# A change to a kernel

A Trainium2 kernel in raw Bass. Each change is traced through the code before it is run; then its result is given, and at the end why.

## The inputs

From the reference program:

~~~python
kernel_name = 'mk_conv_preact_d2_conv_nchw16_35c695'
~~~

The reference program's inputs, by name, type and shape:

~~~text
x: float32 [8, 16, 512, 512]
L0_conv_w_fft_real: float32 [16, 16, 3, 3, 3]
L0_conv_w_fft_imag: float32 [16, 16, 3, 3, 3]
L0_conv_rot_w: float32 [3, 16]
L0_conv_rot_b: float32 [3]
L0_conv_bn_gamma: float32 [3]
L0_conv_bn_beta: float32 [3]
L1_conv_weight: float32 [16, 16, 3, 3]
~~~

## The kernel

This version passes the check below. Parts that the changes do not touch are left out, as marked.

~~~python
import math
from contextlib import ExitStack
import concourse.bass as bass
from concourse import mybir
F32 = mybir.dt.float32
F16 = mybir.dt.float16
BF16 = mybir.dt.bfloat16
I32 = mybir.dt.int32
ALU = mybir.AluOpType
ACT = mybir.ActivationFunctionType
AX = mybir.AxisListType
B, C, H, W = 8, 16, 512, 512
P = 128
NPIX = H * W
GROUP = 2
K3 = 27
PITCH = W // 2 + 1
TROWS = H // 4 + 1
FOUT = TROWS * PITCH
FIN = (TROWS + 1) * PITCH + 1
BANK = 512
CB = 2
CH = CB * BANK
NFULL = FOUT // CH
NCH = NFULL + 1
TAIL = FOUT - NFULL * CH
EDGE = TAIL + PITCH + 2
ROWS_CH = 4
ALL = B * NCH
PASSES = [(whl, xhl, dj) for whl, xhl in ((0, 0), (1, 0), (0, 1)) for dj in range(2)]
NX = 4
NO = 3
AHEAD = 4
LAG = NCH + 2
RING = NCH + 4
RCOLS = RING * CH
NXT = PITCH + 3
SLOTS = 4
TRAIL = 9
GN_EPS, BN_EPS = 1e-5, 1e-5
YS = 16.0
WS = 64.0
X1S = YS * WS
HS = 4.0
VALID = NPIX // 8
TAIL0 = NFULL - 3
PARTS = [(0, 10), (10, 20), (20, TAIL0)]
def by_act(b, n):
    return n < TAIL0 and (n % 3 != 0 if b == 0 else 0 < n < 3)
def dve_chunks(b, lo, hi):
    return [n for n in range(lo, hi) if not by_act(b, n)]
def act_chunks(b):
    return [n for n in range(TAIL0) if by_act(b, n)]
PART_AT = CB * 6 * max(len(dve_chunks(b, 0, TAIL0)) for b in range(2))
TAIL_AT = PART_AT + 3 * (len(PARTS) + 1)
STATS = TAIL_AT + CB * 6 * (NFULL - TAIL0) + 6
NACT = max(len(act_chunks(b)) for b in range(2))
PXP = NPIX // P
ACHUNK = 2048
NACH = PXP * C // ACHUNK
ASLOTS = 8
AROUND = 4
ABLK = ACHUNK // P
AS = 2.0 ** -8
_COLS = [("gm", 128), ("id0", 256), ("id1", 256), ("pmask", 2), ("row0", 1), ("rown", 1)]
_FIRST = [("mask_g", 128), ("fold", 16), ("rep", 128), ("pair", 16), ("id16", 16),
          ("ones", 128), ("u", 9), ("v", 9), ("trig", 4), ("quarter", 1), ("image", 8)]
def places(table):
    at, found = 0, {}
    for name, width in table:
        found[name] = (at, at + width)
        at += width
    return found, at
COL, NCONST = places(_COLS)
FCOL, NFIRST = places(_FIRST)
JOBS = []
# ... lines 77 to 84 left out
def l1_chunk(h):
    k = h % NCH
    return NFULL if k == 0 else k - 1
def conv_program(nc, x_pix, x_tiles, wf, rotw, small, w1band, consts, firsts, out):
    ctx = ExitStack()
    with ctx:
        def sb(name, shape, dt=F32):
            return ctx.enter_context(nc.sbuf_tensor(name, shape, dt))
        def sem(name):
            return ctx.enter_context(nc.semaphore(name))
        big = sb("x1", [P, RCOLS])
        x1 = big[:, :].bitcast(F16).rearrange("p (f n) -> p f n", f=2)
# ... lines 97 to 101 left out
        cst = sb("cst", [P, NCONST])
        w32 = sb("w32", [P, 256])
        w132 = sb("w132", [P, 256])
# ... lines 105 to 112 left out
        chl = sb("chl", [P, 2], F16)
        smallp = sb("smallp", [P, 9])
        rw = sb("rw", [C, 3])
        ps = ctx.enter_context(nc.psum_tensor("ps", [P, 8, BANK], F32))
        psf = ps[:, :, :].rearrange("p a b -> p (a b)")
        taps = nc.dram_tensor("taps_scratch", [B, C, 5, 5, C], F32).ap()
        at_ = [0]
        def early(width, parts=P):
            a = at_[0]
            at_[0] = a + width
            return big[0:parts, a:a + width]
        apix = early(ASLOTS * ACHUNK).rearrange("p (s n) -> p s n", s=ASLOTS)
        gmask = early(B * P).rearrange("p (b q) -> p b q", b=B)
        colsum, gcol, gtmp = early(B), early(1), early(P)
        gram = early(B * C, C).rearrange("p (b c) -> p b c", b=B)
        zpad = early(400)
        tapsb = early(256, 9 * B)
        TAPS_AT = at_[0]
        early(at_[0] % 2)
        alo = early(AROUND * ACHUNK // 2).bitcast(BF16).rearrange("p (s k c) -> p s k c", s=AROUND, k=ABLK)
        ahi = early(AROUND * ABLK * (P + 2) // 2).bitcast(F16).rearrange("p (s k c) -> p s k c", s=AROUND, k=ABLK)
        first = early(NFIRST)
        zerof = early(P + 1)
        wfs = early(256, 2 * K3)
        zt, zu = early(9 * B, 2 * K3), early(9 * B, 2 * K3)
        zc = early(384)
        assert at_[0] <= RCOLS
        TAPS_SLOT = min((TAPS_AT - 256) // (CH // 2), RING - 1)
        def c(name, parts=P):
            if name in COL:
                a, z = COL[name]
                return cst[0:parts, a:z]
            a, z = FCOL[name]
            return first[0:parts, a:z]
        const_in = sem("const_in")
        a_in = [sem(f"a_in{s}") for s in range(ASLOTS)]
        a_gram = sem("a_gram")
        a_hi = sem("a_hi")
        a_lo = sem("a_lo")
        a_zero = sem("a_zero")
        a_part = sem("a_part")
        a_mask = sem("a_mask")
        zpe = sem("zpe")
        zve = sem("zve")
        zac = sem("zac")
        zdma = sem("zdma")
        taps_rest = sem("taps_rest")
        x_in = [sem(f"x_in{s}") for s in range(NX)]
        w_in = sem("w_in")
        w_soft = sem("w_soft")
        pad_done = sem("pad_done")
# ... lines 164 to 169 left out
        hi1_ready = sem("hi1_ready")
        lo1_done = sem("lo1_done")
# ... lines 172 to 183 left out
        passed = sem("passed")
        def hold(eng, signal, value):
            eng.wait_ge(signal, value)
            eng.sem_inc(passed, 1)
        block = ctx.enter_context(nc.Block())
        stat = {name: sm[:, k:k + 1] for k, name in enumerate(
            ("A1", "V1", "fA", "E1", "kp", "d", "u", "spare", "A", "Q", "M", "neg", "v", "half", "seed", "y", "h", "cc",
             "alpha", "S", "SS"))}
        def taps_out(eng, b, signal):
            for row in range(3):
                eng.dma_start(taps[b, :, 1 + row, 1:4, :].rearrange("c q o -> q c o"),
                              tapsb[9 * b + 3 * row:9 * b + 3 * row + 3, :].rearrange("q (c o) -> q c o", c=C)
                              ).then_inc(signal, 16)
        def load_weights(eng, b, groups, signal):
            for half, r in groups:
                for ci in range(2):
                    g = ((half * 2 + r) * 2 + ci) * C
                    for rows, m in (((r, 4), 0),) if half == 0 else (((2 + r, 2), 0), ((r, 2), 128)):
                        eng.dma_start(w32[g:g + C, m:m + 64 * rows[1]].rearrange("c (a m) -> c a m", m=64),
                                      taps[b, :, rows[0]:rows[0] + rows[1], ci:ci + 4, :].rearrange(
                                          "c a q o -> c a (q o)")).then_inc(signal, 16)
        def reads(n):
            return CH if n < NFULL else TAIL + 1
        def writes(n):
            return CH if n < NFULL else TAIL
        def banks_of(n):
            return (reads(n) + BANK - 1) // BANK
        def psum_of(job, width):
            at_ = (job % SLOTS) * CH
            return psf[:, at_:at_ + width]
        def x1_slot(g):
            return (g % RING) * CH
        @block.sync
        def _(sp):
            for dst, src in ((cst[:, :], consts), (first, firsts), (rw[:, :], rotw), (smallp[:, :], small),
                             (wfs, wf), (w132[:, :], w1band)):
                sp.dma_start(dst, src).then_inc(const_in, 16)
            with sp.Fori(0, B) as b:
                with sp.Fori(0, NACH // ASLOTS) as jj:
                    for s in range(ASLOTS):
                        k = b * NACH + jj * ASLOTS + s
                        hold(sp, a_lo, k + 1)
                        sp.dma_start(apix[:, s, :], x_pix[b, :, bass.ds((jj * ASLOTS + s) * ACHUNK, ACHUNK)]
                                     ).then_inc(a_in[s], 16)
            def load_x(g):
                b, n = divmod(g, NCH)
                if g >= NX:
                    sp.wait_ge(lo0_ready, g - NX + 1)
                sp.dma_start(xin[:, g % NX, 0:writes(n)], x_tiles[b, :, n * CH:n * CH + writes(n)]
                             ).then_inc(x_in[g % NX], 16)
            for g in range(NX):
                load_x(g)
            hold(sp, zve, Z_ZPAD)
            sp.dma_start(taps.rearrange("b c p q o -> (b c) (p q o)"), zpad).then_inc(zdma, 16)
            hold(sp, zdma, 16)
            hold(sp, zve, Z_TAPS)
            taps_out(sp, 0, zdma)
            hold(sp, zdma, 16 * 4)
            load_weights(sp, 0, ((1, 0), (1, 1)), w_in)
            def store(h):
                b, n = h // NCH, l1_chunk(h)
                sp.wait_ge(o_done, h + 1)
                sp.dma_start(out[b, :, n * CH:n * CH + writes(n)], outb[:, h % NO, 0:writes(n)]
                             ).then_inc(out_done[h % NO], 16)
            for g in range(NX, 2 * NX):
                load_x(g)
            for g in range(ALL + LAG):
                b, n = divmod(g, NCH)
                if g + 2 * NX < ALL:
                    load_x(g + 2 * NX)
                if n == 8 and b < B - 1:
                    sp.wait_ge(w0_ready, b + 1)
                    sp.wait_ge(taps_rest, 16 * 3 * (B - 1))
                    load_weights(sp, b + 1, ((0, 0), (0, 1), (1, 0), (1, 1)), w_in)
                if g >= LAG:
                    store(g - LAG)
            for s in range(NO):
                sp.wait_ge(out_done[s], 16 * ((ALL - s + NO - 1) // NO))
        @block.tensor
        def _(pe):
            pe.sem_inc(a_gram, AROUND)
            pe.wait_ge(a_zero, 1)
            with pe.Fori(0, B // 2) as bb:
                for h in range(2):
                    b = bb * 2 + h
                    accs = [ps[:, 2 * part + h, 0:P + 1] for part in range(2)]
                    pe.wait_ge(a_mask, b + 1)
                    for acc in accs:
                        nc.tensor.matmul(acc, zerof[:, 0:P], zerof[:, 0:P + 1], start=True, stop=False)
                    with pe.Fori(0, NACH // ASLOTS) as jj:
                        for s in range(ASLOTS):
                            pe.wait_ge(a_lo, b * NACH + jj * ASLOTS + s + 1 + ASLOTS)
                            for q in range(ABLK):
                                rhs = ahi[:, s % AROUND, q, 0:P + 1]
                                nc.tensor.matmul(accs[0], ahi[:, s % AROUND, q, 0:P], rhs, start=False, stop=False)
                                mm = nc.tensor.matmul(accs[1], alo[:, s % AROUND, q, :], rhs, start=False, stop=False)
                            mm.then_inc(a_gram, 1)
                    for acc in accs:
                        mm = nc.tensor.matmul(acc, zerof[:, 0:P], zerof[:, 0:P + 1], start=False, stop=True)
                    mm.then_inc(zpe, 1)
            def mm(out_, lhs, rhs, last=True):
                m = nc.tensor.matmul(out_, lhs, rhs, start=True, stop=True)
                if last:
                    m.then_inc(zpe, 1)
            pe.wait_ge(const_in, 16 * 6)
            pe.wait_ge(zve, Z_SUMS)
            for h in range(2):
                mm(ps[0:C, 2 + h, 0:512], c("fold"), gmask[:, 4 * h:4 * h + 4, :].rearrange("p b q -> p (b q)"), False)
            mm(ps[0:C, 4, 0:B], c("fold"), colsum)
            pe.wait_ge(zve, Z_MOM)
            mm(ps[0:C, 4, 16:32], c("pair", C), zc[0:C, 0:16])
            pe.wait_ge(zve, Z_WA)
            for b in range(B):
                mm(ps[0:C, 4, 64 + 3 * b:67 + 3 * b], gram[:, b, :], zc[0:C, 72 + 3 * b:75 + 3 * b], b == B - 1)
            pe.wait_ge(zve, Z_FORMS)
            mm(ps[:, 5, 0:72], c("ones", C), zc[0:C, 96:168], False)
            mm(ps[:, 5, 128:160], c("rep", C), zc[0:C, 320:352])
            pe.wait_ge(zve, Z_T)
            mm(ps[0:9 * B, 6, 0:256], zt, wfs)
            pe.wait_ge(zve, Z_MOST)
            mm(ps[0:C, 7, 0:B], zc[0:9 * B, 352:368], c("image", 9 * B))
            pe.wait_ge(zve, Z_BOUND)
            mm(ps[:, 7, 16:24], c("ones", C), zc[0:C, 368:376])
            def quarter(layer, i, n, job, k, half, kind, q, first, last):
                whl, xhl, dj = PASSES[k]
                rows = slice(64 * half, 64 * half + 64)
# ... lines 310 to 326 left out
            def chunk_of(job):
                layer, i = JOBS[job]
                return i % NCH if layer == 0 else l1_chunk(i)
            def ready(job):
                layer, i = JOBS[job]
                b, k = divmod(i, NCH)
                if layer == 0:
                    pe.wait_ge(lo0_ready, i + 1 if k == NFULL else i + 2)
                    if k == 0:
                        pe.wait_ge(w0_ready, b + 1)
                elif k == 0:
                    pe.wait_ge(wrapped, b + 1)
                    pe.wait_ge(l1_ready, b + 1)
                if job >= SLOTS:
                    layer, i = JOBS[job - SLOTS]
                    if layer == 0:
                        pe.wait_ge(lo1_done, i + 1)
                        if i % NCH == NFULL:
                            pe.wait_ge(st_read, i // NCH + 1)
                    else:
                        pe.wait_ge(o_done, i + 1)
            pe.wait_ge(zve, Z_S)
            banks = [(job, q) for job in range(len(JOBS)) for q in range(banks_of(chunk_of(job)))]
            means = {JOB0[b * NCH + NFULL] + 3: b for b in range(B)}
            for at_ in range(len(banks) * len(PASSES) + TRAIL):
                for half in range(2):
# ... lines 353 to 358 left out
                    if half == 0 and k == 0:
                        if q == 0:
                            ready(job)
                        if ends and job in means:
                            b = means[job]
                            pe.wait_ge(st_in, b + 1)
                            nc.tensor.matmul(ps[:, CB * ((job - 3) % SLOTS) + 1, 0:2], c("gm"), sm[:, 8:10],
                                             start=True, stop=True).then_inc(st_pe, 1)
                    if half == 1 and k == 0:
                        pe.wait_ge(lower_done, turn + 1)
                    for kind in range(2):
                        done = quarter(layer, i, chunk_of(job), job, k, half, kind, q, half == 0 and k == 0,
                                       half == 1 and k == len(PASSES) - 1)
                    if k == len(PASSES) - 1 and half == 0:
                        done.then_inc(lower_done, 1)
                    if k == len(PASSES) - 1 and half == 1 and ends:
                        done.then_inc(pe_done, 1)
        @block.scalar
        def _(act):
            with act.Fori(0, B) as b:
                with act.Fori(0, NACH // ASLOTS) as jj:
                    for s in range(ASLOTS):
                        act.wait_ge(a_in[s], 16 * (b * (NACH // ASLOTS) + jj + 1))
                        act.wait_ge(a_gram, b * NACH + jj * ASLOTS + s + 1)
                        nc.scalar.activation(ahi[:, s % AROUND, :, 0:P], apix[:, s, :].rearrange("p (k c) -> p k c", c=P),
                                             ACT.Identity, scale=AS).then_inc(a_hi, 1)
            act.wait_ge(zve, Z_VAR)
            nc.scalar.activation(zc[0:C, 48:64], zc[0:C, 32:48], ACT.Sqrt).then_inc(zac, 1)
            act.wait_ge(zve, Z_BNVAR)
            nc.scalar.activation(zc[:, 176:179], zc[:, 172:175], ACT.Sqrt).then_inc(zac, 1)
            act.wait_ge(zve, Z_ANGLE)
            nc.scalar.activation(zc[:, 232:240], zc[:, 224:232], ACT.Tanh, bias=zc[:, 188:189]).then_inc(zac, 1)
            act.wait_ge(zac, 3)
            nc.scalar.activation(zc[:, 248:256], zc[:, 232:240], ACT.Sin, bias=c("quarter"), scale=math.pi / 4
                                 ).then_inc(zac, 1)
            act.wait_ge(zac, 4)
            trig = c("trig", 2 * K3)
            for k in range(2):
                nc.scalar.activation(zc[0:2 * K3, 256 + 8 * k:264 + 8 * k], zc[0:2 * K3, 248:256], ACT.Sin,
                                     bias=trig[:, 2 * k + 1:2 * k + 2], scale=trig[:, 2 * k:2 * k + 1]).then_inc(zac, 1)
            def hi0(g):
                b, n = divmod(g, NCH)
                w = CH if n < NFULL else EDGE
                act.wait_ge(pad_done, g + 1)
                if g >= NX:
                    act.wait_ge(pe_done, JOB0[g - NX] + 1)
                nc.scalar.activation(nat[:, 0, (g % NX) * CH:(g % NX) * CH + w], xin[:, g % NX, 0:w], ACT.Identity,
                                     scale=gnp[:, 1, b:b + 1]).then_inc(hi0_ready, 1)
            def hi1(g):
                b, n = divmod(g, NCH)
                at_ = x1_slot(g)
                if g == TAPS_SLOT:
                    act.wait_ge(taps_rest, 16 * 3 * (B - 1))
                act.wait_ge(summed, g + 1)
                if by_act(b, n):
                    k = act_chunks(b).index(n)
                    nc.scalar.activation(x1[:, 0, at_:at_ + CH], psum_of(JOB0[g], CH), ACT.Identity,
                                         scale=gnp[:, 5, b:b + 1], accum_out=act_sum[:, 0, k:k + 1])
                    nc.scalar.activation(x1[:, 1, at_:at_ + CH].bitcast(BF16), psum_of(JOB0[g], CH), ACT.Square,
                                         scale=gnp[:, 5, b:b + 1], accum_out=act_sum[:, 1, k:k + 1]
                                         ).then_inc(hi1_ready, 1)
                    return
                nc.scalar.activation(x1[:, 0, at_:at_ + writes(n)], psum_of(JOB0[g], writes(n)), ACT.Identity,
                                     scale=gnp[:, 5, b:b + 1]).then_inc(hi1_ready, 1)
            def finish(h):
                b, n = h // NCH, l1_chunk(h)
                if h % NCH == 0:
                    act.wait_ge(bias_ready, b + 1)
                if h >= NO:
                    act.wait_ge(out_done[h % NO], 16 * (h // NO))
                act.wait_ge(pe_done, JOB1[h] + 1)
                nc.scalar.activation(outb[:, h % NO, 0:writes(n)], psum_of(JOB1[h], writes(n)), ACT.Identity,
                                     bias=bias[:, b % 2:b % 2 + 1], scale=1.0 / (HS * X1S)).then_inc(o_done, 1)
            for g in range(NX):
                hi0(g)
            for g in range(ALL + LAG):
                early = g < ALL and g >= NCH and by_act(*divmod(g, NCH))
                if early:
                    hi1(g)
                if g + NX < ALL:
                    hi0(g + NX)
                if g < ALL and not early:
                    hi1(g)
                if g >= LAG:
                    finish(g - LAG)
        @block.gpsimd
        def _(pool):
            G = nc.gpsimd
            steps = [0]
            def link(ins):
                ins.then_inc(pool_step, 1)
                steps[0] += 1
                pool.wait_ge(pool_step, steps[0])
            def meet(views):
                for a, z in views:
                    last = G.tensor_tensor(z, a, z, ALU.add)
                link(last)
                for a, z in views:
                    last = G.tensor_copy(a, z)
                link(last)
            def column_ends(b, lo, hi):
                base = b * NCH * CH
                t = lo
                while t < hi:
                    lap = [(base + t * PITCH + s) // RCOLS for s in (0, PITCH - 1)]
                    z = t + 1
                    while z < hi and [(base + z * PITCH + s) // RCOLS for s in (0, PITCH - 1)] == lap:
                        z += 1
                    a, e = [(base + t * PITCH + s) % RCOLS for s in (0, PITCH - 1)]
                    span = (z - t - 1) * PITCH + 1
                    meet([(x1[:, part, a:a + span:PITCH], x1[:, part, e:e + span:PITCH]) for part in range(2)])
                    t = z
            def row_ends(b):
                base = b * NCH * CH
                done = 0
                while done < PITCH:
                    a, z = ((base + t * PITCH + done) % RCOLS for t in (0, TROWS - 1))
                    w = min(PITCH - done, RCOLS - a, RCOLS - z)
                    meet([(x1[:, part, a:a + w], x1[:, part, z:z + w]) for part in range(2)])
                    done += w
            pool.wait_ge(zve, Z_TAPS)
            pool.wait_ge(zdma, 16 * 4)
            load_weights(pool, 0, ((0, 0), (0, 1)), w_soft)
            for b in range(1, B):
                taps_out(pool, b, taps_rest)
            for b in range(B):
# ... lines 485 to 499 left out
                link(G.tensor_tensor(chl[:, 1:2], stat["cc"], chl[:, 0:1], ALU.subtract))
                at_ = x1_slot(b * NCH + NFULL)
                for part in range(2):
                    last = G.tensor_copy(x1[:, part, at_ + TAIL:at_ + EDGE],
                                         chl[:, part:part + 1].to_broadcast([P, EDGE - TAIL]))
                last.then_inc(wrapped, 1)
        @block.vector
        def _(ve):
            V = nc.vector
            ve.sem_inc(a_lo, ASLOTS)
            ve.sem_inc(a_mask, 2)
            V.memset(ahi[:, :, :, P:P + 1], 1.0)
            V.memset(zerof, 0.0).then_inc(a_zero, 1)
            ve.wait_ge(const_in, 16 * 6)
            with ve.Fori(0, B // 2) as bb:
                for h in range(2):
                    b = bb * 2 + h
                    with ve.Fori(0, NACH // ASLOTS) as jj:
                        for s in range(ASLOTS):
                            ve.wait_ge(a_hi, b * NACH + jj * ASLOTS + s + 1)
                            V.scalar_tensor_tensor(alo[:, s % AROUND, :, :], apix[:, s, :].rearrange("p (k c) -> p k c", c=P),
                                                   AS, ahi[:, s % AROUND, :, 0:P], ALU.mult, ALU.subtract).then_inc(a_lo, 1)
                    ve.wait_ge(zpe, b + 1)
                    V.tensor_copy(gtmp, ps[:, h, 0:P]).then_inc(a_part, 1)
                    V.tensor_copy(gcol[:, 0:1], ps[:, h, P:P + 1]).then_inc(a_part, 1)
                    ve.wait_ge(a_part, 3 * b + 2)
                    V.scalar_tensor_tensor(gtmp, ps[:, 2 + h, 0:P], 2.0, gtmp, ALU.mult, ALU.add).then_inc(a_part, 1)
                    V.tensor_tensor(colsum[:, bass.ds(b, 1)], ps[:, 2 + h, P:P + 1], gcol[:, 0:1], ALU.add)
                    hold(ve, a_part, 3 * b + 3)
                    V.tensor_tensor(gmask[:, bass.ds(b, 1), :].rearrange("p b q -> p (b q)"), gtmp,
                                    c("mask_g"), ALU.mult).then_inc(a_mask, 1)
            steps = [0]
            def post(ins):
                ins.then_inc(dve_step, 1)
                steps[0] += 1
                return steps[0]
            def after(step):
                ve.wait_ge(dve_step, step)
            def pad(g):
                b, n = divmod(g, NCH)
                mean = gnp[:, 0, b:b + 1]
                slot = xin[:, g % NX, :]
                ve.wait_ge(x_in[g % NX], 16 * (g // NX + 1))
                if n == 0:
                    V.tensor_copy(slot[:, 0:PITCH], mean.to_broadcast([P, PITCH]))
# ... lines 545 to 548 left out
                else:
                    lo, rows = ROWS_CH * n, ROWS_CH
                V.tensor_copy(slot[:, lo:lo + (rows - 1) * PITCH + 1:PITCH], mean.to_broadcast([P, rows])
                              ).then_inc(pad_done, 1)
            def lo0(g):
                b, n = divmod(g, NCH)
                w = CH if n < NFULL else EDGE
                a = (g % NX) * CH
                ve.wait_ge(hi0_ready, g + 1)
                ins = V.scalar_tensor_tensor(nat[:, 1, a:a + w], xin[:, g % NX, 0:w], gnp[:, 1, b:b + 1],
                                             nat[:, 0, a:a + w], ALU.mult, ALU.subtract)
                if g % NX == 0:
                    after(post(ins))
                    ins = V.tensor_copy(nat[:, :, NX * CH:NX * CH + NXT], nat[:, :, 0:NXT])
                ins.then_inc(lo0_ready, 1)
            count = [0]
            def go(ins):
                count[0] += 1
                ins.then_inc(zve, 1)
                return count[0]
            def need(step):
                ve.wait_ge(zve, step)
            def link(ins):
                need(go(ins))
                return count[0]
            pe_steps = [B]
            act_steps = [0]
            def after_pe():
                pe_steps[0] += 1
                ve.wait_ge(zpe, pe_steps[0])
            def after_act(times=1):
                act_steps[0] += times
                ve.wait_ge(zac, act_steps[0])
            def at(k, n):
                assert k == n, (k, n)
            link(V.memset(zpad, 0.0))
            ve.wait_ge(a_mask, B + 2)
            at(link(V.tensor_scalar(colsum, colsum, AS, None, ALU.mult)), Z_SUMS)
            after_pe()
            for hh in range(2):
                n = go(V.tensor_reduce(gram[:, 4 * hh:4 * hh + 4, :],
                                       ps[0:C, 2 + hh, :].rearrange("p (b k c) -> p b c k", b=4, k=8),
                                       AX.X, ALU.add))
            go(V.tensor_copy(zc[0:C, 0:8], ps[0:C, 4, 0:8]))
            need(n)
            diag = wtmp[0:C, 0:B * C].rearrange("p (b c) -> p b c", b=B)
            link(V.tensor_tensor(diag, gram, c("id16", C).unsqueeze(1).to_broadcast([C, B, C]), ALU.mult))
            at(link(V.tensor_reduce(zc[0:C, 8:16], diag, AX.X, ALU.add)), Z_MOM)
            after_pe()
            gmean, scale0, self0, conv0 = (zc[0:C, 320 + 8 * k:328 + 8 * k] for k in range(4))
            both, roots, tmp2, invs = zc[0:C, 32:48], zc[0:C, 48:64], zc[0:C, 304:320], zc[0:C, 16:32]
            var, square, tmp = both[:, 0:8], both[:, 8:16], tmp2[:, 0:8]
            n = go(V.tensor_copy(gmean, ps[0:C, 4, 16:24]))
            go(V.tensor_scalar(square, ps[0:C, 4, 24:32], GN_EPS, None, ALU.add))
            need(n)
            link(V.tensor_tensor(tmp, gmean, gmean, ALU.mult))
            at(link(V.scalar_tensor_tensor(var, ps[0:C, 4, 24:32], GN_EPS, tmp, ALU.add, ALU.subtract)), Z_VAR)
            def newton(inv, std, var, tmp):
                link(V.reciprocal(inv, std))
                link(V.tensor_tensor(tmp, inv, inv, ALU.mult))
                link(V.scalar_tensor_tensor(tmp, tmp, -0.5, var, ALU.mult, ALU.mult))
                link(V.scalar_tensor_tensor(inv, tmp, 1.5, inv, ALU.add, ALU.mult))
# ... lines 611 to 613 left out
            def by_form(a):
                return a.unsqueeze(2).to_broadcast([C, B, 3])
# ... lines 616 to 634 left out
            def bo(a):
                return a.rearrange("p (b o) -> p b o", o=3)
            def ob(a):
                return a.rearrange("p (b o) -> p o b", o=3)
            def by_b(a):
                return a.unsqueeze(1).to_broadcast([P, B, 3])
# ... lines 641 to 664 left out
            def by_image(a):
                return a.unsqueeze(2).to_broadcast([n2, B, 9])
            def by_tap(a):
                return a.unsqueeze(1).to_broadcast([n2, B, 9])
# ... lines 669 to 685 left out
            def lo1(g):
                b, n = divmod(g, NCH)
                at_ = x1_slot(g)
                ve.wait_ge(hi1_ready, g + 1)
                V.scalar_tensor_tensor(x1[:, 1, at_:at_ + writes(n)], psum_of(JOB0[g], writes(n)), gnp[:, 5, b:b + 1],
                                       x1[:, 0, at_:at_ + writes(n)], ALU.mult, ALU.subtract).then_inc(lo1_done, 1)
            def by_columns(job, lo, rows):
                pairs = bass.AP(tensor=psf.tensor, offset=(job % SLOTS) * CH + lo, ap=[psf.ap[0], [PITCH, rows], [1, 2]])
                return post(V.tensor_tensor(pairs, pairs, c("pmask").unsqueeze(1).to_broadcast([P, rows, 2]), ALU.mult))
            def one_column(job, at_, side):
                one = psum_of(job, CH)[:, at_:at_ + 1]
                return post(V.tensor_tensor(one, one, c("pmask")[:, side:side + 1], ALU.mult))
            def mask(g):
                n, job = g % NCH, JOB0[g]
                ve.wait_ge(pe_done, job + 1)
                if n == 0:
                    row = psum_of(job, CH)[:, 0:PITCH]
# ... lines 703 to 711 left out
            def sums(g):
                b, n = divmod(g, NCH)
                if by_act(b, n):
                    ve.sem_inc(summed, 1)
                    return
                acc = psum_of(JOB0[g], CH)
                for k in range((writes(n) + BANK - 1) // BANK):
                    at_ = (TAIL_AT + (n - TAIL0) * CB * 6 if n >= TAIL0 else len(dve_chunks(b, 0, n)) * CB * 6) + 6 * k
                    ins = V.bn_stats(stats[:, at_:at_ + 6], acc[:, k * BANK:min((k + 1) * BANK, writes(n))])
                ins.then_inc(summed, 1)
            def high(dst, src, kind):
                return V.tensor_copy(dst[:, 0, kind].rearrange("p d (a m) -> p a d m", a=2),
                                     src[:, 128 * kind:128 * kind + 128].rearrange("p (a d m) -> p a d m", a=2, d=2))
            def low(dst, src, kind):
                hi, lo = [dst[:, part, kind].rearrange("p d (a m) -> p a d m", a=2) for part in range(2)]
                return V.tensor_tensor(lo, src[:, 128 * kind:128 * kind + 128].rearrange(
                    "p (a d m) -> p a d m", a=2, d=2), hi, ALU.subtract)
            def weights0(b, part):
                if part == 0:
                    ve.wait_ge(w_in, 16 * (12 * b + 8))
                    if b == 0:
                        ve.wait_ge(w_soft, 16 * 4)
                    after(post(V.tensor_scalar(wtmp[:, :], w32[:, :], gnp[:, 3, b:b + 1], None, ALU.mult)))
                elif part == 1:
                    after(post(V.scalar_tensor_tensor(wtmp[:, :], c("id0"), gnp[:, 2, b:b + 1], wtmp[:, :],
                                                      ALU.mult, ALU.add)))
                elif part == 2:
                    high(wc0[:, b % 2], wtmp, 0)
                    after(post(high(wc0[:, b % 2], wtmp, 1)))
                else:
                    low(wc0[:, b % 2], wtmp, 0)
                    low(wc0[:, b % 2], wtmp, 1).then_inc(w0_ready, 1)
            def part_sums(b, k):
                chunks = dve_chunks(b, *PARTS[k])
                a = len(dve_chunks(b, 0, chunks[0])) * CB * 6
                triple = stats[:, PART_AT + 3 * k:PART_AT + 3 * k + 3]
                if b < 2:
                    V.memset(triple[:, 0:1], float(CH * len(chunks)))
                after(post(V.bn_aggr(triple[:, 1:3], stats[:, a:a + CB * 6 * len(chunks)])))
                after(post(V.tensor_scalar(triple[:, 2:3], triple[:, 2:3], float(CH * len(chunks)), None, ALU.mult)))
# ... lines 752 to 758 left out
                k1 = post(V.tensor_reduce(stat["S"], act_sum[:, 0, 0:some], AX.X, ALU.add))
                k2 = post(V.tensor_reduce(stat["SS"], act_sum[:, 1, 0:some], AX.X, ALU.add))
                after(k1)
                k3 = post(V.tensor_scalar(triple[:, 1:2], stat["S"], bound, 1.0 / (HS * count), ALU.mult, ALU.mult))
# ... lines 763 to 765 left out
                k4 = post(V.tensor_scalar(stat["S"], triple[:, 1:2], triple[:, 1:2], -count, ALU.mult, ALU.mult))
                after(k4)
                after(post(V.tensor_scalar(triple[:, 2:3], stat["SS"], 1.0 / (HS * HS), stat["S"], ALU.mult, ALU.add)))
            def moments(b):
                post(V.tensor_scalar(stat["d"], gnp[:, 0, b:b + 1], -X1S, stat["kp"], ALU.mult, ALU.add))
                after(post(V.bn_aggr(sm[:, 0:2], stats[:, PART_AT:])))
                post(V.tensor_scalar(stat["E1"], stat["A1"], stat["A1"], stat["V1"], ALU.mult, ALU.add))
                post(V.tensor_scalar(stat["fA"], stat["A1"], FOUT / VALID, None, ALU.mult))
                k4 = post(V.tensor_scalar(stat["A"], stat["A1"], FOUT / VALID, stat["d"], ALU.mult, ALU.subtract))
                after(k4)
                k5 = post(V.tensor_scalar(stat["u"], stat["fA"], stat["A"], stat["d"], ALU.add, ALU.mult))
                after(k5)
                V.tensor_scalar(stat["Q"], stat["E1"], FOUT / VALID, stat["u"], ALU.mult, ALU.subtract).then_inc(st_in, 1)
            def spread(b):
                got = ps[:, CB * (JOB0[b * NCH + NFULL] % SLOTS) + 1, 0:2]
                ve.wait_ge(st_pe, b + 1)
                after(post(V.tensor_copy(stat["M"], got[:, 0:1])))
                V.tensor_scalar(stat["neg"], stat["M"], stat["M"], got[:, 1:2], ALU.mult, ALU.subtract).then_inc(st_read, 1)
                ve.wait_ge(st_read, b + 1)
                k1 = post(V.tensor_scalar(stat["v"], stat["neg"], -1.0, GN_EPS * X1S * X1S, ALU.mult, ALU.add))
                post(V.tensor_scalar(bias[:, 2 + b % 2:3 + b % 2], stat["M"], 1.0 / X1S, None, ALU.mult))
                after(k1)
                k2 = post(V.tensor_scalar(stat["seed"].bitcast(I32), stat["v"].bitcast(I32), 1, None, ALU.arith_shift_right))
                post(V.tensor_scalar(stat["half"], stat["neg"], 0.5, -0.5 * GN_EPS * X1S * X1S, ALU.mult, ALU.add))
# ... lines 790 to 792 left out
            def weights1(b):
                ve.wait_ge(alpha_ready, b + 1)
                after(post(V.scalar_tensor_tensor(wtmp1[:, :], w132[:, :], stat["alpha"], id1s[:, :], ALU.mult, ALU.add)))
                high(wc1[:, b % 2], wtmp1, 0)
                after(post(high(wc1[:, b % 2], wtmp1, 1)))
                low(wc1[:, b % 2], wtmp1, 0)
                low(wc1[:, b % 2], wtmp1, 1).then_inc(l1_ready, 1)
            def biased(b):
                h = b * NCH
                ve.wait_ge(pe_done, JOB1[h] + 1)
                V.tensor_scalar(bias[:, b % 2:b % 2 + 1], psum_of(JOB1[h], CH)[:, TAIL:TAIL + 1], -1.0 / (HS * X1S),
                                bias[:, 2 + b % 2:3 + b % 2], ALU.mult, ALU.add).then_inc(bias_ready, 1)
# ... lines 805 to 809 left out
            for g in range(ALL + LAG):
# ... lines 811 to 824 left out
                if n == NFULL:
                    ve.wait_ge(summed, g + 1)
                    moments(b)
                    lo1(g)
# ... lines 829 to 839 left out
                elif by_act(b, n):
# ... lines 841 to 843 left out
                    if g + NX < ALL:
                        lo0(g + NX)
                else:
                    if g + NX < ALL:
                        lo0(g + NX)
                    lo1(g)
                for k, (_, hi) in enumerate(PARTS):
                    if n == hi:
                        part_sums(b, k)
                if n == (TAIL0 + 1 if b == 0 else 5):
                    act_part(b)
                if n == 2:
                    after(post(V.tensor_scalar(id1s[:, :], c("id1"), gnp[:, 4, b:b + 1], None, ALU.mult)))
                if b < B - 1 and 14 <= n < 18:
                    weights0(b + 1, n - 14)
Z_ZPAD = 1
Z_SUMS = 2
Z_MOM = Z_SUMS + 5
Z_VAR = Z_MOM + 4
Z_WA = Z_VAR + 4 + 1
Z_FORMS = Z_WA + 3 + 4 + 1
Z_BNVAR = Z_FORMS + 3 + 10
Z_ANGLE = Z_BNVAR + 4 + 3
Z_T = Z_ANGLE + 3
Z_TAPS = Z_T + 1
Z_MOST = Z_TAPS + 1
Z_BOUND = Z_MOST + 1
Z_S = Z_BOUND + 3
def row_first(band):
    import numpy as np
    return np.ascontiguousarray(band.reshape(P, 2, 2, 2, 32).transpose(0, 1, 3, 2, 4)).reshape(P, 256)
def constants():
    import numpy as np
    k = np.zeros((P, NCONST), np.float32)
    early = np.zeros((P, NFIRST), np.float32)
    def put(name, a):
        to, (lo, hi) = (k, COL[name]) if name in COL else (early, FCOL[name])
        a = np.asarray(a, np.float32)
        to[0:a.shape[0], lo:hi] = a.reshape(a.shape[0], hi - lo)
    p = np.arange(P)
    ch = p % C
    put("mask_g", (p[:, None] // C) == (p[None, :] // C))
    put("fold", (ch[:, None] == np.arange(C)[None, :]) / (AS * AS * NPIX))
    put("gm", (ch[:, None] // GROUP == ch[None, :] // GROUP) / (8 * GROUP))
    put("rep", np.arange(C)[:, None] == ch[None, :])
    c16 = np.arange(C)
    put("pair", (c16[:, None] // GROUP == c16[None, :] // GROUP) / GROUP)
    put("id16", np.eye(C))
    put("ones", np.ones((P, P)))
    half, r, ci = p // 64, p // 32 % 2, p // 16 % 2
    id0, id1 = np.zeros((P, 2, 2, 64)), np.zeros((P, 2, 2, 64))
    for kind in range(2):
        rows0 = 2 * (half if kind == 0 else 1 - half) + r
        rows1 = 2 * (half if kind == 0 else 1 - half) + 1 - r
        for dj in range(2):
            for m in range(64):
                a, e, o_ = m // 32, m // 16 % 2, m % 16
                id0[:, kind, dj, m] = (ch == o_) & (rows0 == 2 - a) & (2 * dj + ci == 2 - e)
                id1[:, kind, dj, m] = (ch == o_) & (rows1 == 1 + a) & (2 * dj + 1 - ci == 1 + e)
    put("id0", row_first(id0))
# ... lines 904 to 918 left out
    put("u", np.concatenate([np.cos(ang), -np.sin(ang)]) * g * np.tile(flip, (2, 1)))
    put("v", np.concatenate([np.sin(ang), np.cos(ang)]) * g * np.tile(flip * np.sign(fs)[:, None], (2, 1)))
    put("trig", np.tile(trig, (2, 1)))
# ... lines 922 to 929 left out
    rows = np.zeros((B, 4, 2, C, TROWS + 1, PITCH), np.float32)
    rows[:, :, :, :, 1:TROWS, 1:] = x.reshape(B, C, H // 4, 4, W // 2, 2).transpose(0, 3, 5, 1, 2, 4)
    t[:, :, 0:FIN - 1] = rows.reshape(B, P, FIN - 1)
    wf = np.concatenate([np.asarray(a).reshape(C, C, K3).transpose(2, 1, 0).reshape(K3, C * C) for a in (wr, wi)])
    small = np.ascontiguousarray(np.broadcast_to(
        np.concatenate([np.asarray(rot_b), np.asarray(gamma), np.asarray(beta)])[None, :], (P, 9)))
    w1 = np.asarray(w1)
    band = np.zeros((2, 2, 2, C, 2, 2, 2, 2, C), np.float32)
    for half in range(2):
# ... lines 939 to 948 left out
    consts, firsts = constants()
# ... lines 950 to 952 left out
def kernel(x, L0_conv_w_fft_real, L0_conv_w_fft_imag, L0_conv_rot_w, L0_conv_rot_b, L0_conv_bn_gamma,
# ... lines 954 to 960 left out
    args = [nc.dram_tensor(name, a.shape, F32, kind="ExternalInput").ap() for name, a in arrays.items()]
    out = nc.dram_tensor("out", (B, P, FOUT), F32, kind="ExternalOutput").ap()
# ... lines 963 to 967 left out
~~~

## The check

Each version is built for the chip and then run in the instruction-level simulator with its race detector on. The run must end, and the outputs must be finite and agree with the reference within bounds. A version can fail by a data race, a semaphore race, a deadlock, NaN or inf, wrong values, a read of memory that it has not written, or a refusal by the build. The simulator fills memory that was never written with NaN and refuses most reads of bytes that still belong to an earlier tile. The race detector takes semaphore waits and drains, with what follows from them, as order. Queue order serves between TensorE's matmuls and transposes, except in the row-tile case below; on another engine it does not order a compute instruction's write after an earlier compute instruction's read, whatever the distance. It also counts as data races, when nothing orders them, two engines on one PSUM bank and 32-partition quadrant, reads included; two matmuls from different row tiles of one tiling mode into one bank and quadrant; and two Pool instructions in which different Q7 cores both read or both write the same 16 partitions, the cores being counted from each operand's start partition. A wait on an engine's compute instruction covers its earlier compute instructions. Most reads of SBUF or PSUM bytes last written under another tensor's name are refused, padding included.

## Change 1, to the kernel above

~~~diff
--- before.py
+++ after.py
@@ -63,7 +63,7 @@
 ABLK = ACHUNK // P
 AS = 2.0 ** -8
 _COLS = [("gm", 128), ("id0", 256), ("id1", 256), ("pmask", 2), ("row0", 1), ("rown", 1)]
-_FIRST = [("mask_g", 128), ("fold", 16), ("rep", 128), ("pair", 16), ("id16", 16),
+_FIRST = [("mask_g", 128), ("fold", 16), ("fold2", 16), ("rep", 128), ("pair", 16), ("id16", 16),
           ("ones", 128), ("u", 9), ("v", 9), ("trig", 4), ("quarter", 1), ("image", 8)]
 def places(table):
     at, found = 0, {}
@@ -122,8 +122,8 @@
             at_[0] = a + width
             return big[0:parts, a:a + width]
         apix = early(ASLOTS * ACHUNK).rearrange("p (s n) -> p s n", s=ASLOTS)
-        gmask = early(B * P).rearrange("p (b q) -> p b q", b=B)
-        colsum, gcol, gtmp = early(B), early(1), early(P)
+        gmask = early(2 * B * P).rearrange("p (f b q) -> p f b q", f=2, b=B)
+        colsum = early(2 * B).rearrange("p (f b) -> p f b", f=2)
         gram = early(B * C, C).rearrange("p (b c) -> p b c", b=B)
         zpad = early(400)
         tapsb = early(256, 9 * B)
@@ -145,12 +145,13 @@
             a, z = FCOL[name]
             return first[0:parts, a:z]
         const_in = sem("const_in")
+        late_in = sem("late_in")
+        folded = sem("folded")
         a_in = [sem(f"a_in{s}") for s in range(ASLOTS)]
         a_gram = sem("a_gram")
         a_hi = sem("a_hi")
         a_lo = sem("a_lo")
         a_zero = sem("a_zero")
-        a_part = sem("a_part")
         a_mask = sem("a_mask")
         zpe = sem("zpe")
         zve = sem("zve")
@@ -196,12 +197,13 @@
                               ).then_inc(signal, 16)
         def load_weights(eng, b, groups, signal):
             for half, r in groups:
-                for ci in range(2):
-                    g = ((half * 2 + r) * 2 + ci) * C
-                    for rows, m in (((r, 4), 0),) if half == 0 else (((2 + r, 2), 0), ((r, 2), 128)):
-                        eng.dma_start(w32[g:g + C, m:m + 64 * rows[1]].rearrange("c (a m) -> c a m", m=64),
-                                      taps[b, :, rows[0]:rows[0] + rows[1], ci:ci + 4, :].rearrange(
-                                          "c a q o -> c a (q o)")).then_inc(signal, 16)
+                g = (half * 2 + r) * 2 * C
+                for row, count, m in ((r, 4, 0),) if half == 0 else ((2 + r, 2, 0), (r, 2, 128)):
+                    for ci in range(2):
+                        at_ = g + ci * C
+                        eng.dma_start(w32[at_:at_ + C, m:m + 64 * count].rearrange("c (a m) -> c a m", m=64),
+                                      taps[b, :, row:row + count, ci:ci + 4, :].rearrange("c a q o -> c a (q o)")
+                                      ).then_inc(signal, 16)
         def reads(n):
             return CH if n < NFULL else TAIL + 1
         def writes(n):
@@ -215,9 +217,6 @@
             return (g % RING) * CH
         @block.sync
         def _(sp):
-            for dst, src in ((cst[:, :], consts), (first, firsts), (rw[:, :], rotw), (smallp[:, :], small),
-                             (wfs, wf), (w132[:, :], w1band)):
-                sp.dma_start(dst, src).then_inc(const_in, 16)
             with sp.Fori(0, B) as b:
                 with sp.Fori(0, NACH // ASLOTS) as jj:
                     for s in range(ASLOTS):
@@ -233,13 +232,15 @@
                              ).then_inc(x_in[g % NX], 16)
             for g in range(NX):
                 load_x(g)
+            for dst, src in ((cst[:, :], consts), (w132[:, :], w1band)):
+                sp.dma_start(dst, src).then_inc(late_in, 16)
             hold(sp, zve, Z_ZPAD)
             sp.dma_start(taps.rearrange("b c p q o -> (b c) (p q o)"), zpad).then_inc(zdma, 16)
             hold(sp, zdma, 16)
             hold(sp, zve, Z_TAPS)
             taps_out(sp, 0, zdma)
             hold(sp, zdma, 16 * 4)
-            load_weights(sp, 0, ((1, 0), (1, 1)), w_in)
+            load_weights(sp, 0, ((1, 0),), w_in)
             def store(h):
                 b, n = h // NCH, l1_chunk(h)
                 sp.wait_ge(o_done, h + 1)
@@ -263,11 +264,11 @@
         def _(pe):
             pe.sem_inc(a_gram, AROUND)
             pe.wait_ge(a_zero, 1)
-            with pe.Fori(0, B // 2) as bb:
+            def gram_pair(bb):
                 for h in range(2):
                     b = bb * 2 + h
                     accs = [ps[:, 2 * part + h, 0:P + 1] for part in range(2)]
-                    pe.wait_ge(a_mask, b + 1)
+                    pe.wait_ge(a_mask, 4 * b + 4)
                     for acc in accs:
                         nc.tensor.matmul(acc, zerof[:, 0:P], zerof[:, 0:P + 1], start=True, stop=False)
                     with pe.Fori(0, NACH // ASLOTS) as jj:
@@ -281,15 +282,28 @@
                     for acc in accs:
                         mm = nc.tensor.matmul(acc, zerof[:, 0:P], zerof[:, 0:P + 1], start=False, stop=True)
                     mm.then_inc(zpe, 1)
+            def fold(h):
+                pe.wait_ge(a_mask, 4 * (4 * h + 4 + 2))
+                for f, name in enumerate(("fold", "fold2")):
+                    m = nc.tensor.matmul(ps[0:C, 6 + h, 0:512], c(name),
+                                         gmask[:, f, 4 * h:4 * h + 4, :].rearrange("p b q -> p (b q)"),
+                                         start=f == 0, stop=f == 1)
+                m.then_inc(folded, 1)
+            with pe.Fori(0, B // 2 - 1) as bb:
+                gram_pair(bb)
+            pe.wait_ge(const_in, 16 * 4)
+            fold(0)
+            with pe.Fori(B // 2 - 1, B // 2) as bb:
+                gram_pair(bb)
             def mm(out_, lhs, rhs, last=True):
                 m = nc.tensor.matmul(out_, lhs, rhs, start=True, stop=True)
                 if last:
                     m.then_inc(zpe, 1)
-            pe.wait_ge(const_in, 16 * 6)
-            pe.wait_ge(zve, Z_SUMS)
-            for h in range(2):
-                mm(ps[0:C, 2 + h, 0:512], c("fold"), gmask[:, 4 * h:4 * h + 4, :].rearrange("p b q -> p (b q)"), False)
-            mm(ps[0:C, 4, 0:B], c("fold"), colsum)
+            fold(1)
+            for f in range(2):
+                m = nc.tensor.matmul(ps[0:C, 4, 0:B], c("fold"), colsum[:, f, :], start=f == 0, stop=f == 1)
+            m.then_inc(folded, 1)
+            pe.wait_ge(late_in, 16 * 2)
             pe.wait_ge(zve, Z_MOM)
             mm(ps[0:C, 4, 16:32], c("pair", C), zc[0:C, 0:16])
             pe.wait_ge(zve, Z_WA)
@@ -375,6 +389,8 @@
                         done.then_inc(pe_done, 1)
         @block.scalar
         def _(act):
+            for dst, src in ((first, firsts), (rw[:, :], rotw), (smallp[:, :], small), (wfs, wf)):
+                act.dma_start(dst, src).then_inc(const_in, 16)
             with act.Fori(0, B) as b:
                 with act.Fori(0, NACH // ASLOTS) as jj:
                     for s in range(ASLOTS):
@@ -429,7 +445,11 @@
                 act.wait_ge(pe_done, JOB1[h] + 1)
                 nc.scalar.activation(outb[:, h % NO, 0:writes(n)], psum_of(JOB1[h], writes(n)), ACT.Identity,
                                      bias=bias[:, b % 2:b % 2 + 1], scale=1.0 / (HS * X1S)).then_inc(o_done, 1)
-            for g in range(NX):
+            for g in range(2):
+                hi0(g)
+            act.wait_ge(zdma, 16 * 4)
+            load_weights(act, 0, ((1, 1),), w_in)
+            for g in range(2, NX):
                 hi0(g)
             for g in range(ALL + LAG):
                 early = g < ALL and g >= NCH and by_act(*divmod(g, NCH))
@@ -507,11 +527,12 @@
         def _(ve):
             V = nc.vector
             ve.sem_inc(a_lo, ASLOTS)
-            ve.sem_inc(a_mask, 2)
+            ve.sem_inc(a_mask, 8)
+            V.memset(zpad, 0.0).then_inc(zve, 1)
             V.memset(ahi[:, :, :, P:P + 1], 1.0)
             V.memset(zerof, 0.0).then_inc(a_zero, 1)
-            ve.wait_ge(const_in, 16 * 6)
-            with ve.Fori(0, B // 2) as bb:
+            ve.wait_ge(const_in, 16 * 4)
+            def halves_pair(bb):
                 for h in range(2):
                     b = bb * 2 + h
                     with ve.Fori(0, NACH // ASLOTS) as jj:
@@ -520,14 +541,21 @@
                             V.scalar_tensor_tensor(alo[:, s % AROUND, :, :], apix[:, s, :].rearrange("p (k c) -> p k c", c=P),
                                                    AS, ahi[:, s % AROUND, :, 0:P], ALU.mult, ALU.subtract).then_inc(a_lo, 1)
                     ve.wait_ge(zpe, b + 1)
-                    V.tensor_copy(gtmp, ps[:, h, 0:P]).then_inc(a_part, 1)
-                    V.tensor_copy(gcol[:, 0:1], ps[:, h, P:P + 1]).then_inc(a_part, 1)
-                    ve.wait_ge(a_part, 3 * b + 2)
-                    V.scalar_tensor_tensor(gtmp, ps[:, 2 + h, 0:P], 2.0, gtmp, ALU.mult, ALU.add).then_inc(a_part, 1)
-                    V.tensor_tensor(colsum[:, bass.ds(b, 1)], ps[:, 2 + h, P:P + 1], gcol[:, 0:1], ALU.add)
-                    hold(ve, a_part, 3 * b + 3)
-                    V.tensor_tensor(gmask[:, bass.ds(b, 1), :].rearrange("p b q -> p (b q)"), gtmp,
-                                    c("mask_g"), ALU.mult).then_inc(a_mask, 1)
+                    for f in range(2):
+                        V.tensor_tensor(gmask[:, f, bass.ds(b, 1), :].rearrange("p b q -> p (b q)"), ps[:, 2 * f + h, 0:P],
+                                        c("mask_g"), ALU.mult).then_inc(a_mask, 1)
+                        V.tensor_scalar(colsum[:, f, bass.ds(b, 1)], ps[:, 2 * f + h, P:P + 1], AS, None, ALU.mult
+                                        ).then_inc(a_mask, 1)
+            def fold_sums(h):
+                ve.wait_ge(folded, h + 1)
+                return V.tensor_reduce(gram[:, 4 * h:4 * h + 4, :],
+                                       ps[0:C, 6 + h, :].rearrange("p (b k c) -> p b c k", b=4, k=8),
+                                       AX.X, ALU.add)
+            with ve.Fori(0, B // 2 - 1) as bb:
+                halves_pair(bb)
+            fold_sums(0).then_inc(zve, 1)
+            with ve.Fori(B // 2 - 1, B // 2) as bb:
+                halves_pair(bb)
             steps = [0]
             def post(ins):
                 ins.then_inc(dve_step, 1)
@@ -561,7 +589,7 @@
                     after(post(ins))
                     ins = V.tensor_copy(nat[:, :, NX * CH:NX * CH + NXT], nat[:, :, 0:NXT])
                 ins.then_inc(lo0_ready, 1)
-            count = [0]
+            count = [2]
             def go(ins):
                 count[0] += 1
                 ins.then_inc(zve, 1)
@@ -581,14 +609,8 @@
                 ve.wait_ge(zac, act_steps[0])
             def at(k, n):
                 assert k == n, (k, n)
-            link(V.memset(zpad, 0.0))
-            ve.wait_ge(a_mask, B + 2)
-            at(link(V.tensor_scalar(colsum, colsum, AS, None, ALU.mult)), Z_SUMS)
-            after_pe()
-            for hh in range(2):
-                n = go(V.tensor_reduce(gram[:, 4 * hh:4 * hh + 4, :],
-                                       ps[0:C, 2 + hh, :].rearrange("p (b k c) -> p b c k", b=4, k=8),
-                                       AX.X, ALU.add))
+            n = go(fold_sums(1))
+            ve.wait_ge(folded, 3)
             go(V.tensor_copy(zc[0:C, 0:8], ps[0:C, 4, 0:8]))
             need(n)
             diag = wtmp[0:C, 0:B * C].rearrange("p (b c) -> p b c", b=B)
@@ -857,8 +879,7 @@
                 if b < B - 1 and 14 <= n < 18:
                     weights0(b + 1, n - 14)
 Z_ZPAD = 1
-Z_SUMS = 2
-Z_MOM = Z_SUMS + 5
+Z_MOM = 2 + 4
 Z_VAR = Z_MOM + 4
 Z_WA = Z_VAR + 4 + 1
 Z_FORMS = Z_WA + 3 + 4 + 1
@@ -884,6 +905,7 @@
     ch = p % C
     put("mask_g", (p[:, None] // C) == (p[None, :] // C))
     put("fold", (ch[:, None] == np.arange(C)[None, :]) / (AS * AS * NPIX))
+    put("fold2", 2.0 * (ch[:, None] == np.arange(C)[None, :]) / (AS * AS * NPIX))
     put("gm", (ch[:, None] // GROUP == ch[None, :] // GROUP) / (8 * GROUP))
     put("rep", np.arange(C)[:, None] == ch[None, :])
     c16 = np.arange(C)
~~~

### Trace

1. The hunks in diff order.
- `_FIRST` gains `fold2`, 16 columns.
- `gmask` doubles to two planes, `colsum` becomes 2×8, and `gcol` and `gtmp` go. This moves everything laid out after them in `big`.
- `late_in` and `folded` arrive and `a_part` goes.
- `load_weights` is reordered.
- Constant loads split: four on ACT (`const_in`), two on SP (`late_in`).
- SP loads only group (1,0) of the first weights; ACT takes (1,1) after `hi0(1)`.
- PE gets `gram_pair` and `fold` (banks 6 and 7), with new `a_mask` counts.
- VE writes `gmask`/`colsum` straight from PSUM and does `fold_sums`; the `zpad` memset moves to the front.
- `count` starts at 2, `Z_SUMS` goes and `Z_MOM = 6`; `fold2` is filled in.

2. Do the `zve` numbers agree? The `zpad` memset gives 1 and `fold_sums(0)` gives 2. From `count = [2]`, `fold_sums(1)` gives 3, the copy of bank 4 gives 4, the `diag` link 5 and the reduce 6. `Z_MOM = 2 + 4` is 6. `need(n)` with 3 covers both halves of `gram`. On `zpe`, the old column-sum increment and one `after_pe()` both go, so the `pair` matmul gives B+1 and the next `after_pe` waits for B+1.

3. Can the gram banks be overwritten early? `a_mask` starts at 8 and gains 4 per image. `pe.wait_ge(a_mask, 4 * b + 4)`: images 0 and 1 need 4 and 8; image 2 needs 12, which is image 0 drained from banks 0 and 2; image 7 needs 32, images 0 to 5 drained. `fold(0)` waits for 24, images 0 to 3; `fold(1)` waits for 40, all. The banks are protected.

4. Does `fold` meet VE in a bank? `fold(0)` writes bank 6, `fold(1)` bank 7, and the column sums go to bank 4. VE reads after `folded` reaches 1, 2 and 3 respectively, and gram uses banks 0 to 3. The next use of bank 4 waits for `Z_MOM`, and banks 6 and 7 for later `zve` steps. The order of waits, PE `fold(0)` after three pairs and VE `fold_sums(0)` after three pairs, has no cycle. Values match too: the old `gtmp` was high plus twice low, and `fold` plus `fold2` over the two accumulated planes gives the same.

5. Are constants landed before use? `mask_g`, `fold`, `fold2`, `rw`, `smallp` and `wfs` lie under `const_in` 64, awaited by VE and PE. `cst` and `w132` lie under `late_in`; PE waits for 32 before the `pair` matmul, and VE's first `after_pe` follows that matmul, so later VE readers such as `c("id0")` are ordered through PE.

6. Do the weight counts hold? For image 0, (1,0) on SP has 2×2 = 4 DMAs and (1,1) on ACT has 4, making `w_in` 128, as `16 * (12 * b + 8)` asks. `w_soft` gets 4. ACT waits `zdma` 64 after `hi0(0)` and `hi0(1)`; these need only the pads. VE's order of the first pads and `weights0(0)` is in left-out lines, so no claim is made there.

7. Where do the early buffers now lie? Sizes: PITCH 257, TROWS 129, FOUT 33153, CH 1024, NFULL 32, NCH 33, RING 37, RCOLS 37888.
Before: 16384 + 1024 + 8 + 1 + 128 + 128 + 400 + 256 gives `TAPS_AT` 18329, with `tapsb` in fp32 columns 18073 to 18329.
After: 16384 + 2048 + 16 + 128 + 400 + 256 gives 19232, with `tapsb` in 18976 to 19232.
The region's end: 19232 + 4096 + 4160 + 479 + 129 + 256 + 144 + 384 = 28880, under 37888, so space holds. `early(at_[0] % 2)` is now `early(0)`, an empty slice whose result is dropped; the printed lines do not settle whether the builder minds.

8. Which x1 bytes does `tapsb` alias? `x1` views `big` as F16 with `"p (f n) -> p f n"`, f=2, so plane 0 is fp32 columns 0 to 18944 and plane 1 is 18944 to 37888. Slot s of plane 0 covers 512·s to 512·(s+1); slot s of plane 1 adds 18944.
Before, 18073 to 18329 sat inside plane 0 slot 35 (17920 to 18432), and `TAPS_SLOT = min((TAPS_AT - 256) // (CH // 2), RING - 1)` gave 35: the guard in `hi1` named exactly that slot.
After, 18976 to 19232 sits inside plane 1 slot 0 (18944 to 19456). The formula gives min(37, 36) = 36, plane 0 slot 36 (18432 to 18944), which does not hold `tapsb`.

9. Does anything else hold back the write of plane 1 slot 0? Its first writer is chunk g=0. `by_act(0, 0)` is false since 0 % 3 is 0, so `lo1(0)` on VE writes `x1[:, 1, 0:1024]` over all 128 partitions, after only `ve.wait_ge(hi1_ready, 1)`. `hi1(0)` waits `summed`; that leads to `pe_done`, `lo0_ready` and `w0_ready` 1, and so to `w_in` 128 and `w_soft` 64.
The readers are the seven Pool `taps_out(pool, b, taps_rest)` calls, 21 DMAs from partitions 9 to 71 of `tapsb`. They are issued after the `w_soft` loads and signal only `taps_rest`. `w_soft` reaching 64 therefore says nothing about them, and the Trainium skill's "DMA: Bandwidth & Descriptors" page gives the completion semaphore as the only ordering: neither queue nor engine orders two DMAs.
The waits on `taps_rest` printed are at `g == TAPS_SLOT`, now 36, on ACT, and at n == 8 on SP. Both come too late for g=0, and nothing printed puts one before `lo1(0)`.

10. Could SP's own `taps_out` for image 0 race too? It is followed by `hold(sp, zdma, 64)` before the loads that feed `w_in`, so that read is ordered. The fault is confined to images 1 to 7. Were the write to land first, taps of later images would also be wrong, but the unordered pair is reported from order alone, whatever the timing.

11. Weighing: counts, banks and the constant split hold. The layout shift makes `lo1(0)` overwrite `tapsb` with no order against the Pool DMAs, on every schedule. Lesser doubts are the empty `early(0)` slice and the unseen start-up order of VE. The forecast is a data race between the Pool DMA reads of `tapsb` and the VE write of plane 1, slot 0.

Verdict before the run: it fails with a data race (chance of passing: 8 in 100).

### Result

The version failed with a data race.

~~~text
RaceCondition: Single-core race (core 0)
WRITE(x1) without proper synchronization with prior op READ(x1) that updates taps_rest to 16, but this WRITE only waited on taps_rest >= 0. The prior op is SDMA packets on SWDGE queue 0 (qPoolDynamic) engines 0,1,2 (#4 on engine 0).
Prior Instruction I-31778 :  PL DMACopy out=[dt.float32@taps_scratch_set+6496:[[16, 3], [400, 16], [1, 16]]] in=[dt.float32@x1_set+359968:[[37888, 3], [16, 16], [1, 16]]] queue=qPoolDynamic mode=Copy oob_is_err=True cce_op=AluOpType.bypass single_packet=False ant_dge_precooked=False  update:S[taps_rest]+=16
Current Instruction I-32801 : DVE TensorScalarPtr wait:S[hi1_ready]>=1 out=[dt.float16@x1_set+37888:[[75776, 128], [1, 1024]]] in=[dt.float32@ps_set:[[4096, 128], [1, 1024]], dt.float32@gnp_set+40:[[48, 128], [1, 1]], dt.float16@x1_set:[[75776, 128], [1, 1024]]] op0=AluOpType.mult reverse0=False op1=AluOpType.subtract reverse1=False apply_transpose=False is_tensor_scalar_addr=False is_scalar_tensor_tensor=True is_tensor_tensor_scan=False negate_second_output=False  update:S[lo1_done]++1
~~~

## Trying a fix

Step 9 found this: the read at `x1_set+359968` is partition 9, column 18976 of `tapsb`, and the write at fp16 offset 37888 is plane 1, slot 0. Allocating `tapsb` directly after `gmask`, columns 18432 to 18688, returns it to plane 0, in the slot that `TAPS_SLOT` guards.

~~~diff
--- before.py
+++ after.py
@@ -124,9 +124,9 @@
         apix = early(ASLOTS * ACHUNK).rearrange("p (s n) -> p s n", s=ASLOTS)
         gmask = early(2 * B * P).rearrange("p (f b q) -> p f b q", f=2, b=B)
+        tapsb = early(256, 9 * B)
+        TAPS_AT = at_[0]
         colsum = early(2 * B).rearrange("p (f b) -> p f b", f=2)
         gram = early(B * C, C).rearrange("p (b c) -> p b c", b=B)
         zpad = early(400)
-        tapsb = early(256, 9 * B)
-        TAPS_AT = at_[0]
         early(at_[0] % 2)
         alo = early(AROUND * ACHUNK // 2).bitcast(BF16).rearrange("p (s k c) -> p s k c", s=AROUND, k=ABLK)
~~~

`TAPS_AT` becomes 18688, so `TAPS_SLOT` is 36, whose plane 0 columns 18432 to 18944 hold all of `tapsb`; `hi1(36)` waits for 336. The total stays 28880. `zpad` now reaches into plane 1, slot 0, but its DMA is ordered through `zdma` and `w_in` before `lo1(0)`. The remaining risk is an access in the left-out lines, or a later fault that this race hid. Chance of passing: 88 in 100.

The patched version passed the check.

The run confirms that `tapsb` in plane 0, slot 36 ends the reported race and that no other fault shows in the simulator; the patched version was not run on a chip. The patch cures the fault: it only reorders the allocations, adds no wait and keeps the whole change. The `min(..., RING - 1)` clamp can still hide an overshoot in a later layout. Taking it out alone would not have ordered the reads, since a wait at `g == 37` on ACT does not come before `lo1(0)` either.

## Why change 1 failed

The rule that decides the case is the one on the Trainium skill's DMA page: of the values of a DMA's completion semaphore, only the full one says that the DMA is over. The overwrite of `tapsb` therefore has to follow a wait for all 21 DMAs.

Before the change that protection was the wait in `hi1` at `g == TAPS_SLOT`, with `tapsb` inside that slot. The `min` then hid the overshoot: unclamped, the formula gave 37, a slot that the ring does not have.

On a chip nothing orders the overwrite after the reads, so taps of images 1 to 7 can be corrupted; how often is not run.

The trace in hindsight. Steps 8 and 9 decided it, and they hold.

The results settle two doubts. The empty `early(0)` slice of step 7 did not stop the build. The start-up order left open in step 6, which rested on left-out lines, let the patched version run to its end.

To carry over. When a change resizes buffers that are overlaid on a later tensor, recompute which plane and slot each one now falls in, and check that the index naming the guarded slot, a clamp such as `min(..., RING - 1)` included, still points at the first writer of those bytes.
